# A change to a kernel

A Trainium2 kernel in Tile. Each change is traced through the code before it is run; then its result is given, and at the end why.

## The inputs

From the reference program:

~~~python
kernel_name = 'mk_gnn_ffn_d4_gnn_r16_bab3b4'
~~~

The reference program's inputs, by name, type and shape:

~~~text
x: float32 [625, 512]
src: int32 [20000]
dst: int32 [20000]
edge_attr_4: float32 [20000, 4]
edge_attr_8: float32 [20000, 8]
L0_gnn_W1: float32 [512, 512]
L0_gnn_b1: float32 [512]
L0_gnn_W2: float32 [512, 512]
L0_gnn_b2: float32 [512]
L0_ffn_Ws: float32 [512, 8]
L0_ffn_bs: float32 [8]
L0_ffn_W1: float32 [8, 512, 128]
L0_ffn_b1: float32 [8, 128]
L0_ffn_W2: float32 [8, 128, 512]
L0_ffn_b2: float32 [8, 512]
L1_gnn_W_up0: float32 [128, 128]
L1_gnn_W_up1: float32 [128, 128]
L1_gnn_W_mlp1: float32 [8, 64]
L1_gnn_W_mlp2: float32 [64, 64]
L1_gnn_W_mlp3: float32 [64, 64]
L1_gnn_W_mlp4: float32 [64, 512]
L1_gnn_W_out0: float32 [256, 128]
L1_gnn_W_out1: float32 [256, 128]
L1_ffn_W1: float32 [128, 512]
L1_ffn_b1: float32 [128]
L1_ffn_W2: float32 [128, 128]
L1_ffn_b2: float32 [128]
L1_ffn_W3: float32 [512, 128]
L1_ffn_b3: float32 [512]
L2_gnn_W: float32 [512, 1024]
L2_gnn_b: float32 [512]
L2_ffn_W_ih: float32 [4, 2048, 512]
L2_ffn_W_hh: float32 [4, 2048, 512]
L2_ffn_b_ih: float32 [4, 2048]
L2_ffn_b_hh: float32 [4, 2048]
L2_ffn_W_sel: float32 [4, 1536]
L2_ffn_b_sel: float32 [4]
L3_gnn_W_l: float32 [512, 512]
L3_gnn_b_l: float32 [512]
L3_gnn_W_r: float32 [512, 512]
L3_gnn_gamma: float32 [512]
L3_gnn_beta: float32 [512]
L3_ffn_w_q: float32 [512, 512]
L3_ffn_keys: float32 [8, 256, 2, 32]
L3_ffn_weight_down_embed: float32 [4096, 512]
L3_ffn_weight_up_embed: float32 [4096, 512]
~~~

## The kernel

This version passes the check below. Parts that the changes do not touch are left out, as marked.

~~~python
import math
from contextlib import ExitStack
import concourse.bass as bass
import concourse.tile as tile
from concourse import mybir
from concourse.bass import ds
from concourse.masks import make_identity
from concourse._compat import with_exitstack
F32 = mybir.dt.float32
BF16 = mybir.dt.bfloat16
F16 = mybir.dt.float16
I32 = mybir.dt.int32
U32 = mybir.dt.uint32
AF = mybir.ActivationFunctionType
ALU = mybir.AluOpType
AX = mybir.AxisListType
PSUM = bass.MemoryType.PSUM
DRAM = bass.MemoryType.DRAM
PE = mybir.EngineType.PE
DVE = mybir.EngineType.DVE
N = 625
D = 512
P = 125
NT = N // P
# ... lines 25 to 27 left out
EG = 4
NG = EJ // EG
# ... lines 30 to 32 left out
IGFO = [0, 2, 1, 3]
@with_exitstack
def kernel_body(ctx: ExitStack, tc: tile.TileContext, a: dict, out: bass.AP):
    nc = tc.nc
    keep = ctx.enter_context(tc.tile_pool(name="keep", bufs=1))
    dram = ctx.enter_context(tc.tile_pool(name="dram", bufs=1, space=DRAM))
    def rows_of(ap, n):
        return bass.AP(tensor=ap.tensor, offset=ap.offset, ap=[[0, P], [1, n]])
    x = keep.tile([P, NT, D], F32, name="x")
    nc.sync.dma_start(x, a["x"].rearrange("(t p) d -> p t d", p=P))
    ident = keep.tile([128, 128], F32, name="ident")
    make_identity(nc, ident)
    ones = keep.tile([128, 128], F32, name="ones")
# ... lines 46 to 52 stand in the diff
    icnt = keep.tile([P, NT], F32, name="icnt")
    def layernorm(pool, n, xs, nt):
        rows = xs.shape[0]
# ... lines 56 to 85 left out
    with tc.tile_pool(name="w0", bufs=1) as w0:
# ... lines 87 to 106 left out
        with tc.tile_pool(name="ab1", bufs=1) as ab1, tc.tile_pool(name="ab", bufs=4) as ab:
# ... lines 108 to 113 left out
            nc.gpsimd.iota(nodes, pattern=[[1, N]], base=0, channel_multiplier=0,
                           allow_small_or_imprecise_dtypes=True)
# ... lines 116 to 121 left out
                        hd = ab.tile([P, w], F16, name="hd")
# ... lines 123 to 131 left out
            pc = psum.tile([P, NT], F32, name="cnt")
# ... lines 133 to 149 left out
                    ps = psum.tile([P, D], F32, name="mm")
# ... lines 151 to 162 left out
                ps = psum.tile([P, P], F32, name="mm")
# ... lines 164 to 175 left out
                ps = psum.tile([P, 8], F32, name="cnt")
# ... lines 177 to 179 left out
                mx = l0w.tile([P, 1], F32, name="mx")
# ... lines 181 to 202 left out
                    ps = psum.tile([P, D], F32, name="mm")
# ... lines 204 to 209 left out
    with tc.tile_pool(name="l1", bufs=1) as l1:
# ... lines 211 to 231 left out
        nc.gpsimd.iota(nodes, pattern=[[1, N]], base=0, channel_multiplier=0,
                       allow_small_or_imprecise_dtypes=True)
# ... lines 234 to 248 left out
                ps = psum.tile([P, 4, 128], F32, name="mm")
# ... lines 250 to 272 left out
            fl = l1u.tile([1, 3, NT], F32, name="fl")
# ... lines 274 to 305 left out
        with tc.tile_pool(name="ed", bufs=1) as ed, \
# ... lines 307 to 321 left out
            with tc.tile_critical(), ExitStack() as sems:
                te, ac, ve, gp = nc.tensor, nc.scalar, nc.vector, nc.gpsimd
                h3w = h3T.rearrange("p g e -> p (g e)")
                def semaphore(name):
                    return sems.enter_context(nc.semaphore(f"l1_{name}"))
                def take(engine, sem, n):
                    engine.wait_ge(sem, n).then_inc(sem, -n)
# ... lines 329 to 340 left out
                    gp.inc_swdge_sem([g2d[v]], [16], mode="add")
# ... lines 342 to 438 left out
                def sums(i, v, n):
                    for k in range(2):
# ... lines 441 to 443 left out
                        mm.wait_op(d2p if k else a2p, n, "sem-ge").then_inc(p2d_s if k else p2a, 1)
                te.sem_inc(p2d_s, 2)
                te.sem_inc(p2a, 2)
                for i in range(NT):
# ... lines 448 to 477 left out
                    mm.then_inc(p2e, 1)
# ... lines 479 to 490 left out
                ps = psum.tile([P, 4, 128], F32, name="mm")
# ... lines 492 to 498 left out
    with tc.tile_pool(name="w2", bufs=1) as w2:
        whh = w2.tile([128, 4 * 8192], F32, name="whh")
        steps = N - 1
        dt = 1.0 / steps
        with tc.tile_pool(name="rk", bufs=1) as rk, tc.tile_pool(name="rkw", bufs=3) as rkw:
# ... lines 504 to 548 left out
            df, big = (rk.tile([128, steps], F32, name=n) for n in ("df", "big"))
            cnt = rk.tile([128, 1], F32, name="moved")
            flag = rk.tile([1, 1], I32, name="flag")
            with tc.tile_pool(name="rkps", bufs=1, space=PSUM) as psum:
                p2, p1 = ([psum.tile([128, 512], F32, name=f"{n}{i}") for i in range(3)]
                          for n in ("p2", "p1"))
                pf = psum.tile([1, 1], F32, name="pf")
                with tc.tile_critical(), ExitStack() as sems:
                    te, ac, ve = nc.tensor, nc.scalar, nc.vector
                    three = [PE, mybir.EngineType.Activation, DVE]
                    class Channel:
                        def __init__(self, name, reader):
                            self.sem = sems.enter_context(nc.semaphore(name))
                            self.reader, self.n = reader, 0
                        def mark(self, ins):
                            ins.then_inc(self.sem, 1)
                            self.n += 1
                            return self, self.n
                    def after(ins, token):
                        return ins.wait_op(token[0].sem, token[1], "sem-ge") if token else ins
                    def wait(engine, token):
                        return engine.wait_ge(token[0].sem, token[1])
# ... lines 571 to 579 left out
                    with nc.body("rk_sweep", valid_engines=three):
                        ready = [None] * 3
                        for old, new in ((vs[0], vs[1]), (vs[1], vs[0])):
# ... lines 583 to 589 left out
                            for s in range(4):
# ... lines 591 to 620 left out
                                elif s == 3:
# ... lines 622 to 629 left out
                                    for ch in chunks:
# ... lines 631 to 634 left out
                                        ready[ch] = d2a.mark(wait(ve, t))
                                if check and s == 0:
                                    dd = d2d.mark(after(ve.tensor_tensor(
                                        df, df, df, ALU.mult), dd))
                                elif check and s == 1:
                                    dd = d2p.mark(after(ve.scalar_tensor_tensor(
                                        big, big, 2.0 ** -40, df, ALU.max, ALU.is_lt,
                                        accum_out=cnt), dd))
# ... lines 643 to 646 left out
                        d2p.mark(wait(ve, dd))
                        ready = d2a.mark(wait(ve, dd))
                        for c in channels:
                            c.reader.wait_ge(c.sem, c.n).then_inc(c.sem, -c.n)
# ... lines 651 to 654 left out
            with tc.tile_pool(name="rkps2", bufs=2, space=PSUM) as psum:
# ... lines 656 to 663 left out
                nc.gpsimd.iota(tdt, pattern=[[1, N]], base=0, channel_multiplier=0,
                               allow_small_or_imprecise_dtypes=True)
                nc.vector.tensor_scalar(tdt, tdt, dt, None, ALU.mult)
                for t in range(NT):
                    ps = psum.tile([P, D], F32, name="mm")
# ... lines 669 to 671 left out
        with tc.tile_pool(name="l2", bufs=1) as l2, tc.tile_pool(name="l2w", bufs=2) as l2w, \
                tc.tile_pool(name="l2ps", bufs=2, space=PSUM) as psum:
            wT = l2.tile([128, 2 * NC, D], F32, name="wT")
            nc.sync.dma_start(wT, a["L2_gnn_WT"].rearrange("(c p) d -> p c d", p=128))
            br = l2.tile([1, D], F32, name="br")
            nc.sync.dma_start(br, a["L2_gnn_b"].unsqueeze(0))
            for s in range(4):
                nc.sync.dma_start(whh[:, s * 8192:(s + 1) * 8192], a["L2_ffn_W_hhT"][s])
            n = l2.tile([P, NT, D], F32, name="n")
            nT = l2.tile([128, NC, N], F32, name="nT")
            gT = l2.tile([128, NC, N], F32, name="gT")
# ... lines 683 to 697 stand in the diff
                    tc.tile_pool(name="gxps0", bufs=2, space=PSUM) as psum:
                n = gxn.tile([P, NT, D], F32, name="n")
                layernorm(gxn, n, x, NT)
                transposed(psum, nT, n)
            with tc.tile_pool(name="gxw", bufs=2) as gxw, \
                    tc.tile_pool(name="gxps", bufs=3, space=PSUM) as psum:
# ... lines 704 to 710 left out
                    ps = psum.tile([P, 4], F32, name="sel")
                    product(ps, [(nT[:, c, tok(t)], wsx[:, c, :]) for c in range(NC)])
                    nc.vector.tensor_tensor(lx[:, t, 0:4], ps, bsel, ALU.add)
                nc.sync.dma_start(xl.rearrange("(t p) s -> p t s", p=P), lx)
# ... lines 715 to 718 left out
                nc.vector.tensor_tensor(bi, bi, bh, ALU.add)
                for cb in range(16):
                    wih = gxw.tile([128, NC, 512], F32, name="wih")
# ... lines 722 to 728 stand in the diff
                            ps = psum.tile([128, w], F32, name="mm")
# ... lines 730 to 915 stand in the diff
        wr = l3.tile([128, NC, D], F32, name="wr")
        nc.sync.dma_start(wr, a["L3_gnn_W_rT"].rearrange("(c p) d -> p c d", p=128))
        bgb = l3.tile([128, 3, NC], F32, name="bgb")
        for i, name in enumerate(("b_l", "gamma", "beta")):
# ... lines 920 to 925 left out
        nc.sync.dma_start(wdT, a["L3_ffn_downT"].rearrange("(c p) k -> p c k", p=128))
        wu = l3.tile([128, 2, D], F32, name="wu")
# ... lines 928 to 935 stand in the diff
                    nc.tensor.transpose(ps[:, b, :], hall[:, tok(t), b], ident)
                xv = x[:, t, :].rearrange("p (j b q) -> p b j q", j=4, b=4)
# ... lines 938 to 943 stand in the diff
            layernorm(l3w, n, x, NT)
            transposed(psum, nT, n)
            aggregated(psum, gT, n)
            hT = l3g.tile([128, NC, N], F32, name="hT")
            st = l3g.tile([128, NC, 2, 6], F32, name="st")
            mv = l3g.tile([128, NC, 2], F32, name="mv")
# ... lines 950 to 971 left out
                ps = psum.tile([P, NC, 128], F32, name="mm")
# ... lines 973 to 976 left out
        with tc.tile_pool(name="pr", bufs=1) as pr, tc.tile_pool(name="prw", bufs=2) as prw, \
                tc.tile_pool(name="prps", bufs=2, space=PSUM) as psum:
# ... lines 979 to 990 left out
            for t in range(NT):
# ... lines 992 to 997 left out
                for h in range(8):
                    r0, hc = (h % 4) * 32, h // 4
# ... lines 1000 to 1061 left out
    whh = g["L2_ffn_W_hh"].reshape(4, 4, 4, 128, 4, 4, 32)[:, IGFO]
# ... lines 1063 to 1067 left out
    sel = g["L2_ffn_W_sel"]
    hc = np.zeros((128, 8, 8), sel.dtype)
# ... lines 1070 to 1092 left out
~~~

## The check

Each version is built for the chip and then run in the instruction-level simulator with its race detector on. The run must end, and the outputs must be finite and agree with the reference within bounds. A version can fail by a data race, a semaphore race, a deadlock, NaN or inf, wrong values, a read of memory that it has not written, or a refusal by the build. The simulator fills memory that was never written with NaN and refuses most reads of bytes that still belong to an earlier tile. Tile gives a tile its slot at its first write; tiles of one tag take their slots in the order in which the code first writes them, while other ready work may be reordered; a deadlock over slots is found when the kernel is built.

## Change 1, to the kernel above

~~~diff
--- before.py
+++ after.py
@@ -46,7 +46,10 @@
     nc.vector.memset(ones, 1.0)
     eps = keep.tile([128, 1], F32, name="eps")
     nc.vector.memset(eps, LN_EPS)
-    adj = keep.tile([P, NT, N], F32, name="adj")
+    adjm = keep.tile([128, NT * N], F32, name="adj")
+    adj = adjm[:P].rearrange("p (t n) -> p t n", t=NT)
+    adj_d = dram.tile([P, NT * N], F32, name="adj_d")
+    hall = adjm[:, 0:4 * N].rearrange("p (t b) -> p t b", b=4)
     src_i = keep.tile([P, EJ], I32, name="src_i")
     nc.sync.dma_start(src_i, a["srcT"])
     dst_f = keep.tile([P, EJ], F32, name="dst_f")
@@ -683,15 +686,15 @@
             layernorm(l2w, n, x, NT)
             transposed(psum, nT, n)
             aggregated(psum, gT, n)
+            nc.sync.dma_start(adj_d, adjm[:P])
             for t in range(NT):
                 ps = psum.tile([P, D], F32, name="mm")
                 product(ps, [(nT[:, c, tok(t)], wT[:, c, :]) for c in range(NC)]
                         + [(gT[:, c, tok(t)], wT[:, NC + c, :]) for c in range(NC)]
                         + [(ones[:1, :P], br)])
                 nc.vector.tensor_tensor(x[:, t, :], x[:, t, :], ps, ALU.add)
-        gx = dram.tile([128, 64, N], F32, name="gx")
+        gx = dram.tile([128, 16, N, 4], F32, name="gx")
         xl = dram.tile([N, 8], F32, name="xl")
-        hd = dram.tile([128, N, 4], F32, name="hd")
         with tc.tile_pool(name="gxk", bufs=1) as gxk:
             nT = gxk.tile([128, NC, N], F32, name="nT")
             with tc.tile_pool(name="gxn", bufs=1) as gxn, \
@@ -722,7 +725,7 @@
                     nc.sync.dma_start(
                         wih, a["L2_ffn_W_ihT"][:, cb * 512:(cb + 1) * 512].rearrange(
                             "(c p) q -> p c q", p=128))
-                    go = gxw.tile([128, 4, N], F32, name="go")
+                    go = gxw.tile([128, N, 4], F32, name="go")
                     for b in range(4):
                         col = bi[:, cb * 4 + b:cb * 4 + b + 1]
                         for o, w in HALVES:
@@ -730,186 +733,407 @@
                             product(ps, [(wih[:, c, b * 128:(b + 1) * 128], nT[:, c, o:o + w])
                                          for c in range(NC)])
                             if o == 0:
-                                nc.vector.tensor_scalar(go[:, b, o:o + w], ps, col, None, ALU.add)
+                                nc.vector.tensor_scalar(go[:, o:o + w, b], ps, col, None, ALU.add)
                             else:
-                                nc.scalar.activation(go[:, b, o:o + w], ps, AF.Identity, bias=col)
-                    nc.scalar.dma_start(gx[:, cb * 4:(cb + 1) * 4, :], go)
+                                nc.scalar.activation(go[:, o:o + w, b], ps, AF.Identity, bias=col)
+                    nc.scalar.dma_start(gx[:, cb], go)
+        M, LC, CH = 8, (N - 1) // 8, 6
         with tc.tile_pool(name="ls", bufs=1) as ls, \
                 tc.tile_pool(name="lsps", bufs=1, space=PSUM) as psum:
-            lu = 24
-            xb = ls.tile([128, 8 * (N - 1)], F32, name="xb")
-            nc.sync.dma_start(xb, bass.AP(tensor=xl.tensor, offset=xl.offset + 8,
-                                          ap=[[0, 128], [1, 8 * (N - 1)]]))
+            xr = ls.tile([128, 8 * LC], F32, name="xr")
+            nc.vector.memset(xr, 0.0)
+            nc.sync.dma_start(xr[0:M], bass.AP(tensor=xl.tensor, offset=xl.offset + 8,
+                                          ap=[[8 * LC, M], [1, 8 * LC]]))
             wsel = ls.tile([128, 8, 8], F32, name="wsel")
             nc.sync.dma_start(wsel, a["L2_ffn_W_selhc"])
-            ring = ls.tile([128, 64, 2 * lu], F32, name="ring")
-            hring = ls.tile([128, 2 * lu, 4], F32, name="hring")
-            cc = ls.tile([128, 9], F32, name="cc")
-            ff = ls.tile([128, 8], F32, name="ff")
+            ring = ls.tile([128, 2, 16, M, CH, 4], F32, name="ring")
+            seen = ls.tile([128, LC // CH, 2, 4 * M], F32, name="seen")
+            cc = ls.tile([128, 8 * M + 1], F32, name="cc")
+            cs = cc[:, 1:8 * M + 1].rearrange("p (k m two) -> p k m two", k=4, two=2)[:, :, :, 0]
+            ff = ls.tile([128, 8 * M], F32, name="ff")
             nc.vector.memset(ff, 0.0)
-            hc = ls.tile([128, 4], F32, name="hc")
+            hh = ls.tile([128, 4, 2 * M], F32, name="hh")
+            hm = ls.tile([128, 4, 4, 2 * M], F32, name="hm")
+            nc.vector.memset(hh, 0.0)
+            nc.vector.memset(hm, 0.0)
+            h = hh[:, :, 0:M]
             col = {n: ls.tile([128, w], F32, name=n) for n, w in
-                   (("tig", 256), ("tf", 128), ("to", 128), ("gig", 8), ("gf", 4), ("go", 4),
-                    ("si", 4), ("tg", 4), ("tc", 4), ("so", 4))}
-            mx = ls.tile([1, 8], F32, name="mx")
-            ix = ls.tile([1, 8], U32, name="ix")
-            pl = psum.tile([1, 512], F32, name="pl")
+                   (("tig", 256), ("tf", 128), ("to", 128), ("gig", 8 * M), ("gf", 4 * M),
+                    ("go", 4 * M), ("si", 4 * M), ("tg", 4 * M), ("tc", 4 * M), ("so", 4 * M))}
+            mbx = ls.tile([128, 4, 4, M], F32, name="mbx")
+            hot_m = ls.tile([128, M], F32, name="hot_m")
+            gm = ls.tile([128, 16, 4, M], F32, name="gm")
+            g2 = ls.tile([128, 2, 16 * M], F32, name="g2")
+            gs = ls.tile([128, 16 * M], F32, name="gs")
+            mx = ls.tile([M, 8], F32, name="mx")
+            ix = ls.tile([M, 8], U32, name="ix")
+            ix_f = ls.tile([M, 1], F32, name="ix_f")
+            md = ls.tile([M, 4, M], F32, name="md")
+            cnt = ls.tile([1, 8], F32, name="cnt")
+            nc.vector.memset(cnt, -1.0)
+            hx, hi = ls.tile([1, 8], F32, name="hx"), ls.tile([1, 8], U32, name="hi")
+            hi_f = ls.tile([1, 1], F32, name="hi_f")
+            fl = ls.tile([1, 8], I32, name="fl")
+            state = ls.tile([128, 4 * M + 8], F32, name="state")
+            df = ls.tile([128, 2, 4 * M], F32, name="df")
+            big = ls.tile([128, 2, 4 * M], F32, name="big")
+            nc.vector.memset(big, 0.0)
+            moved = ls.tile([128, 1], F32, name="moved")
+            nc.vector.memset(moved, 1.0)
+            flag = ls.tile([1, 1], I32, name="flag")
+            cell = ls.tile([M, 4, M], F32, name="cell")
+            nc.gpsimd.iota(cell, pattern=[[1, 4], [0, M]], base=0, channel_multiplier=0,
+                           allow_small_or_imprecise_dtypes=True)
+            cell0 = ls.tile([1, 4], F32, name="cell0")
+            nc.gpsimd.iota(cell0, pattern=[[1, 4]], base=0, channel_multiplier=0,
+                           allow_small_or_imprecise_dtypes=True)
+            cell1 = ls.tile([1, 4], F32, name="cell1")
+            nc.gpsimd.iota(cell1, pattern=[[1, 4]], base=1, channel_multiplier=0,
+                           allow_small_or_imprecise_dtypes=True)
+            cold = ls.tile([1, 4], F32, name="cold")
+            nc.vector.tensor_scalar(cold, cell0, 0.0, None, ALU.is_gt)
+            nc.vector.tensor_tensor(cold, cold, cell1, ALU.mult)
+            pl = psum.tile([M, 8], F32, name="pl")
+            mb = psum.tile([128, 4, M], F32, name="mb")
+            pcnt = psum.tile([1, 1], F32, name="pcnt")
             pig = psum.tile([128, 512], F32, name="pig")
             pf = psum.tile([128, 512], F32, name="pf")
             po = psum.tile([128, 512], F32, name="po")
             for t in (pig, pf, po):
                 nc.vector.memset(t, 0.0)
-            g0 = ls.tile([128, 16], F32, name="g0")
-            nc.sync.dma_start(g0, gx[:, 0:16, 0])
-            nc.scalar.activation(col["si"], g0[:, 0:4], AF.Sigmoid)
-            nc.scalar.activation(col["tg"], g0[:, 4:8], AF.Tanh)
-            nc.vector.tensor_tensor(cc[:, 1:9:2], col["si"], col["tg"], ALU.mult)
-            nc.scalar.activation(col["tc"], cc[:, 1:9:2], AF.Tanh)
-            nc.scalar.activation(col["so"], g0[:, 12:16], AF.Sigmoid)
-            nc.vector.tensor_tensor(hc, col["so"], col["tc"], ALU.mult)
-            h0 = ls.tile([128, 4], F32, name="h0")
-            nc.vector.tensor_copy(h0, hc)
-            nc.sync.dma_start(hd[:, 0, :], h0)
+            g0 = ls.tile([128, 4, 4], F32, name="g0")
+            nc.sync.dma_start(g0, gx[:, 0:4, 0, :])
+            c0, h0 = ls.tile([128, 4], F32, name="c0"), ls.tile([128, 4], F32, name="h0")
+            s3 = [ls.tile([128, 4], F32, name=f"s3{i}") for i in range(3)]
+            nc.scalar.activation(s3[0], g0[:, 0, :], AF.Sigmoid)
+            nc.scalar.activation(s3[1], g0[:, 1, :], AF.Tanh)
+            nc.vector.tensor_tensor(c0, s3[0], s3[1], ALU.mult)
+            nc.scalar.activation(s3[1], c0, AF.Tanh)
+            nc.scalar.activation(s3[2], g0[:, 3, :], AF.Sigmoid)
+            nc.vector.tensor_tensor(h0, s3[1], s3[2], ALU.mult)
+            nc.vector.tensor_copy(hall[:, 0, :], h0)
+            nc.vector.tensor_copy(cs, c0.unsqueeze(2).to_broadcast([128, 4, M]))
+            nc.vector.tensor_copy(h, h0.unsqueeze(2).to_broadcast([128, 4, M]))
             with tc.tile_critical(), ExitStack() as sems:
                 def semaphore(name):
-                    return sems.enter_context(nc.semaphore(name))
-                p2d, d2a, a2d, d2d = (semaphore(n) for n in ("p2d", "d2a", "a2d", "d2d"))
-                d2p_h, d2p_s, a2p = (semaphore(n) for n in ("d2p_h", "d2p_s", "a2p"))
-                filled, freed = ([semaphore(f"{n}{i}") for i in range(2)]
-                                 for n in ("filled", "freed"))
+                    return sems.enter_context(nc.semaphore(f"ls_{name}"))
                 def take(engine, sem, n):
                     engine.wait_ge(sem, n).then_inc(sem, -n)
+                p2d, d2a, a2d, d2d, a2p, d2g, g2d, g2g = (semaphore(n) for n in (
+                    "p2d", "d2a", "a2d", "d2d", "a2p", "d2g", "g2d", "g2g"))
+                d2p_h, d2p_m, d2p_f, d2p_o = (semaphore(f"d2p_{n}") for n in "hmfo")
+                p2d_e, d2p_e, d2a_e, d2g_e, d2s_e = (semaphore(f"{n}_e") for n in (
+                    "p2d", "d2p", "d2a", "d2g", "d2s"))
+                freed, filled, landed = (semaphore(n) for n in ("freed", "filled", "landed"))
+                def back(engine, go_on, half, first, second, end):
+                    if half == 0:
+                        engine.br_eq(go_on, 0, on_true=end, on_false=second)
+                    else:
+                        engine.br_ne(go_on, 0, on_true=first, on_false=end)
                 te = nc.tensor
-                at = te.alloc_register("lstm_at")
-                sel = te.alloc_register("lstm_sel")
-                def gates(c, dst, o, w, ks):
+                at, left, last_r, hot_r, go_on = (te.alloc_register(f"ls_{n}") for n in (
+                    "at", "left", "last", "hot", "go_on"))
+                in_c = [te.alloc_register(f"ls_in{c}") for c in range(4)]
+                only = [PE]
+                def gates(c, lhs, dst, o, w, ks, first, last):
+                    mms = []
                     for k in ks:
                         for j in range(4):
                             p0 = c * 8192 + (k * 4 + j) * 512 + o
-                            last = te.matmul(dst[32 * j:32 * j + 1, 0:w], hc[:, k:k + 1],
-                                             whh[:, p0:p0 + w], start=(k == 0), stop=(k == 3), tile_position=(0, 32 * j))
-                    return last
+                            mms.append(te.matmul(
+                                dst[32 * j:32 * j + 2 * M, 0:w], lhs[:, k, :], whh[:, p0:p0 + w],
+                                start=(first and k == 0), stop=(last and k == 3),
+                                tile_position=(0, 32 * j)))
+                    return mms
                 te.reg_mov(at, 0)
-                te.reg_mov(sel, 0)
-                only = [PE]
-                nc.br("lstm_begin1", engines=only)
+                te.reg_mov(left, CH)
+                te.reg_mov(hot_r, 0)
+                nc.br("ls_hot1", engines=only)
                 for c in range(1, 4):
-                    with nc.body(f"lstm_begin{c}", valid_engines=only):
-                        te.br_eq(sel, c, on_true=f"lstm_arm{c}",
-                                 on_false=f"lstm_begin{c + 1}" if c < 3 else "lstm_arm0")
+                    with nc.body(f"ls_hot{c}", valid_engines=only):
+                        te.br_eq(hot_r, c, on_true=f"ls_arm{c}",
+                                 on_false=f"ls_hot{c + 1}" if c < 3 else "ls_arm0")
                 for c in range(4):
-                    with nc.body(f"lstm_arm{c}", valid_engines=only):
-                        step = te.snap(at, min_val=0, max_val=8 * (N - 2))
-                        te.matmul(pl[0:1, 0:8], ident[:, 0:1], xb[:, ds(step, 8)], start=True,
-                                  stop=False)
+                    with nc.body(f"ls_arm{c}", valid_engines=only):
+                        step = te.snap(at, min_val=0, max_val=8 * (LC - 1))
+                        te.matmul(pl, ident[:, 0:M], xr[:, ds(step, 8)], start=True, stop=False)
                         for k in range(4):
-                            mm = te.matmul(pl[0:1, 0:8], cc[:, 2 * k + 1:2 * k + 2],
-                                           wsel[:, 4 + k, :], start=False, stop=False)
+                            mm = te.matmul(pl, cs[:, k, :], wsel[:, 4 + k, :], start=False,
+                                           stop=False)
                             if k == 0:
                                 mm.wait_op(a2p, 1, "sem-ge")
                         for k in range(4):
-                            mm = te.matmul(pl[0:1, 0:8], hc[:, k:k + 1], wsel[:, k, :],
-                                           start=False, stop=(k == 3))
+                            mm = te.matmul(pl, h[:, k, :], wsel[:, k, :], start=False,
+                                           stop=(k == 3))
                             if k == 0:
                                 mm.wait_op(d2p_h, 1, "sem-ge")
                         mm.then_inc(p2d, 1)
-                        gates(c, pig, 0, 256, range(3))
-                        te.reg_load(sel, ix[0:1, 0:1]).wait_op(d2p_s, 1, "sem-ge").then_inc(p2d, 1)
-                        te.br_ne(sel, c, on_true="lstm_other", on_false=f"lstm_go{c}")
-                    with nc.body(f"lstm_go{c}", valid_engines=only):
-                        gates(c, pig, 0, 256, (3,)).then_inc(p2d, 1)
-                        gates(c, pf, 256, 128, range(4)).then_inc(p2d, 1)
-                        gates(c, po, 384, 128, range(4)).then_inc(p2d, 1)
-                        take(te, d2p_s, 1)
-                        take(te, d2p_h, 1)
-                        take(te, a2p, 1)
-                        te.reg_add(at, at, 8)
-                        te.br_lt(at, 8 * (N - 1), on_true=f"lstm_arm{c}", on_false=f"lstm_out{c}")
-                    with nc.body(f"lstm_out{c}", valid_engines=only):
-                        te.br("lstm_end")
-                with nc.body("lstm_other", valid_engines=only):
-                    for j in range(4):
-                        te.matmul(pig[32 * j:32 * j + 1, 0:8], hc[:, 3:4], whh[:, 0:8],
-                                  start=False, stop=True, tile_position=(0, 32 * j))
-                    te.br_lt(sel, 2, on_true="lstm_01", on_false="lstm_23")
-                for lo in (0, 2):
-                    with nc.body(f"lstm_{lo}{lo + 1}", valid_engines=only):
-                        te.br_eq(sel, lo, on_true=f"lstm_to{lo}", on_false=f"lstm_to{lo + 1}")
-                    for c in (lo, lo + 1):
-                        with nc.body(f"lstm_to{c}", valid_engines=only):
-                            gates(c, pig, 0, 256, range(3))
-                            te.br(f"lstm_go{c}")
-                nc.switch_bb("lstm_end")
+                        gates(c, hh, pig, 0, 256, (0, 1), True, False)
+                        te.matmul(mb.rearrange("p c m -> p (c m)"), ones[0:M, :],
+                                  md.rearrange("p c m -> p (c m)"), start=True, stop=True).wait_op(
+                            d2p_m, 1, "sem-ge").then_inc(p2d, 1)
+                        gates(c, hh, pig, 0, 256, (2,), True, False)
+                        gates(c, hh, pf, 256, 128, range(3), True, False)
+                        te.reg_load(last_r, fl[0:1, 4:5]).wait_op(d2p_f, 1, "sem-ge")
+                        te.br_eq(last_r, 0, on_true=f"ls_alone{c}", on_false=f"ls_more{c}")
+                    with nc.body(f"ls_alone{c}", valid_engines=only):
+                        for dst, o, w, ks in ((pig, 0, 256, (3,)), (pf, 256, 128, (3,)),
+                                              (po, 384, 128, range(4))):
+                            gates(c, hh, dst, o, w, ks, True, True)[-1].then_inc(p2d, 1)
+                        te.br("ls_step")
+                    with nc.body(f"ls_more{c}", valid_engines=only):
+                        for dst, o, w, ks in ((pig, 0, 256, (3,)), (pf, 256, 128, (3,)),
+                                              (po, 384, 128, range(4))):
+                            gates(c, hh, dst, o, w, ks, True, False)
+                        for k in range(4):
+                            te.reg_load(in_c[k], fl[0:1, k:k + 1])
+                        te.wait_ge(d2p_o, 1)
+                        te.br("ls_if0")
+                for c in range(4):
+                    nxt = f"ls_if{c + 1}" if c < 3 else "ls_step"
+                    with nc.body(f"ls_if{c}", valid_engines=only):
+                        te.br_eq(in_c[c], 0, on_true=nxt, on_false=f"ls_which{c}")
+                    with nc.body(f"ls_which{c}", valid_engines=only):
+                        te.br_eq(in_c[c], last_r, on_true=f"ls_last{c}", on_false=f"ls_add{c}")
+                    with nc.body(f"ls_add{c}", valid_engines=only):
+                        for dst, o, w in ((pig, 0, 256), (pf, 256, 128), (po, 384, 128)):
+                            gates(c, hm[:, c], dst, o, w, range(4), False, False)
+                        te.br(nxt)
+                    with nc.body(f"ls_last{c}", valid_engines=only):
+                        for dst, o, w in ((pig, 0, 256), (pf, 256, 128), (po, 384, 128)):
+                            gates(c, hm[:, c], dst, o, w, range(4), False, True)[-1].then_inc(p2d, 1)
+                        te.br("ls_step")
+                with nc.body("ls_step", valid_engines=only):
+                    for sem in (d2p_h, d2p_m, d2p_f, d2p_o, a2p):
+                        take(te, sem, 1)
+                    te.reg_add(at, at, 8)
+                    te.reg_add(left, left, -1)
+                    te.br_ne(left, 0, on_true="ls_hot1", on_false="ls_chunk")
+                with nc.body("ls_chunk", valid_engines=only):
+                    te.matmul(pcnt, moved, ones[:, 0:1], start=True, stop=True).wait_op(
+                        d2p_e, 1, "sem-ge").then_inc(p2d_e, 1)
+                    te.reg_mov(left, CH)
+                    te.reg_load(go_on, flag[0:1, 0:1]).wait_op(d2p_e, 2, "sem-ge")
+                    te.reg_load(hot_r, hi[0:1, 0:1])
+                    take(te, d2p_e, 2)
+                    te.br_eq(go_on, 0, on_true="ls_end", on_false="ls_wrap")
+                with nc.body("ls_wrap", valid_engines=only):
+                    te.br_lt(at, 8 * LC, on_true="ls_hot1", on_false="ls_zero")
+                with nc.body("ls_zero", valid_engines=only):
+                    te.reg_mov(at, 0)
+                    te.br("ls_hot1")
+                nc.switch_bb("ls_end")
                 ve = nc.vector
-                own = ve.alloc_register("lstm_own")
+                hot_v, on_v, t_v, s_v, pass_v = (ve.alloc_register(f"ls_v{n}") for n in range(5))
+                only_v = [DVE]
+                hallv = hall[:, 1:N, :].rearrange("p (m r) b -> p r b m", m=M)
+                seenv = seen.rearrange("p k s n -> p (k s n)")
+                class Count:
+                    n = 0
+                def mark(ins):
+                    ins.then_inc(d2d, 1)
+                    Count.n += 1
+                    return Count.n
+                def after(ins, n, sem=None):
+                    return ins.wait_op(sem or d2d, n, "sem-ge")
+                def step(half, u):
+                    n = mark(after(ve.max(mx, pl), 5 * u + 1, p2d))
+                    n = mark(after(ve.max_index(ix, mx, pl), n))
+                    n = mark(after(ve.tensor_copy(ix_f, ix[:, 0:1]), n))
+                    after(ve.scalar_tensor_tensor(
+                        md, cell, ix_f, ident[0:M, 0:M].unsqueeze(1).to_broadcast([M, 4, M]),
+                        ALU.is_equal, ALU.mult), n).then_inc(d2p_m, 1)
+                    n = mark(after(ve.tensor_copy(
+                        mbx, mb.unsqueeze(2).to_broadcast([128, 4, 4, M])), 5 * u + 2, p2d))
+                    ve.wait_ge(d2d, n).then_inc(d2g, 1)
+                    n = mark(ve.tensor_reduce(cnt[:, 0:4], mbx[0:1, :, 0, :], AX.X, ALU.add))
+                    n = mark(after(ve.scalar_tensor_tensor(fl[:, 0:4], cnt[:, 0:4], 0.0, cold,
+                                                           ALU.is_gt, ALU.mult), n))
+                    after(ve.tensor_reduce(fl[:, 4:5], fl[:, 0:4], AX.X, ALU.max),
+                          n).then_inc(d2p_f, 1)
+                    ve.tensor_tensor(
+                        hm[:, :, :, M:2 * M], h.unsqueeze(1).to_broadcast([128, 4, 4, M]),
+                        mbx, ALU.mult).then_inc(d2p_o, 1)
+                    mark(ve.tensor_copy(hot_m, mbx.rearrange("p c g m -> p (c g m)")[:, ds(ve.snap(
+                        hot_v, min_val=0, max_val=3) * (4 * M), M)]))
+                    if u == CH - 1:
+                        n = mark(ve.max(hx, cnt))
+                        n = mark(after(ve.max_index(hi, hx, cnt), n))
+                        n = mark(after(ve.tensor_copy(hi_f, hi[:, 0:1]), n))
+                        mark(after(ve.scalar_tensor_tensor(cold, cell0, hi_f, cell1, ALU.not_equal,
+                                                           ALU.mult), n))
+                    def gate(name, acc, w, o, p):
+                        k = w // 32
+                        t, g = (col[f"{x}{name}"] for x in "tg")
+                        tv = t.rearrange("p (k r) -> p k r", r=32)
+                        hot = hot_m.bitcast(I32)
+                        n = mark(after(ve.transpose(t, acc[:, 0:w]), 5 * u + p, p2d))
+                        n = mark(after(ve.copy_predicated(
+                            tv[:, :, M:2 * M], hot.unsqueeze(1).to_broadcast([128, k, M]),
+                            tv[:, :, 0:M]), n))
+                        ins = ve.tensor_tensor(g.rearrange("p (k m) -> p k m", m=M),
+                                               tv[:, :, M:2 * M],
+                                               gs[:, o * M:(o + k) * M].rearrange(
+                                                   "p (k m) -> p k m", m=M), ALU.add)
+                        after(ins, n).then_inc(d2a, 1)
+                    ve.wait_ge(g2d, u + 1)
+                    gate("ig", pig, 256, 0, 3)
+                    gate("f", pf, 128, 8, 4)
+                    mark(after(ve.tensor_tensor(cc[:, 2:8 * M + 1:2], col["si"], col["tg"],
+                                                ALU.mult), 3 * u + 1, a2d))
+                    n = Count.n
+                    ve.wait_ge(d2d, n)
+                    after(ve.tensor_tensor_scan(cc[:, 0:8 * M], ff, cc[:, 1:8 * M + 1], 0.0,
+                                                ALU.mult, ALU.add), 3 * u + 2, a2d).then_inc(d2a, 1)
+                    gate("o", po, 128, 12, 5)
+                    flat = [col[x].rearrange("p (b m) -> p b m", m=M) for x in ("so", "tc")]
+                    after(ve.tensor_tensor(h, *flat, ALU.mult), 3 * u + 3, a2d).then_inc(d2p_h, 1)
+                    t = ve.snap(t_v, min_val=0, max_val=LC - CH)
+                    mark(ve.tensor_tensor(hallv[:, ds(t + u, 1)].rearrange("p r b m -> p (r b) m"),
+                                          *flat, ALU.mult))
                 ve.sem_inc(d2p_h, 1)
-                with ve.Fori(0, (N - 1) // (2 * lu)):
-                    for half in range(2):
-                        take(ve, filled[half], 32)
-                        with ve.Fori(half * lu, (half + 1) * lu) as r:
-                            ve.max(mx, pl[0:1, 0:8]).wait_op(p2d, 1, "sem-ge").then_inc(d2d, 1)
-                            ve.max_index(ix, mx, pl[0:1, 0:8]).wait_op(
-                                d2d, 1, "sem-ge").then_inc(d2p_s, 1)
-                            ve.reg_load(own, ix[0:1, 0:1]).wait_op(p2d, 2, "sem-ge")
-                            s = ve.snap(own, min_val=0, max_val=3)
-                            here = ring[:, :, ds(r, 1)].rearrange("p c r -> p (c r)")
-                            def gate(name, acc, w, o, p, d):
-                                t, g = col[f"t{name}"], col[f"g{name}"]
-                                ve.transpose(t, acc[:, 0:w]).wait_op(
-                                    p2d, p, "sem-ge").then_inc(d2d, 1)
-                                ve.tensor_tensor(g, t[:, 0:w:32], here[:, ds(s * 16 + o, w // 32)],
-                                                 ALU.add).wait_op(
-                                    d2d, d, "sem-ge").then_inc(d2a, 1)
-                            gate("ig", pig, 256, 0, 3, 2)
-                            ve.tensor_tensor(cc[:, 2:9:2], col["si"], col["tg"], ALU.mult).wait_op(
-                                a2d, 1, "sem-ge").then_inc(d2d, 1)
-                            gate("f", pf, 128, 8, 4, 4)
-                            ve.tensor_tensor_scan(cc[:, 0:8], ff, cc[:, 1:9], 0.0, ALU.mult,
-                                                  ALU.add).wait_op(
-                                a2d, 2, "sem-ge").then_inc(d2a, 1)
-                            gate("o", po, 128, 12, 5, 5)
-                            ve.tensor_tensor(hc, col["so"], col["tc"], ALU.mult).wait_op(
-                                a2d, 3, "sem-ge").then_inc(d2p_h, 1)
-                            ve.tensor_tensor(hring[:, ds(r, 1), :].rearrange("p r b -> p (r b)"),
-                                             col["so"], col["tc"], ALU.mult).then_inc(d2d, 1)
-                            take(ve, p2d, 5)
-                            take(ve, a2d, 3)
-                            take(ve, d2d, 6)
-                        ve.sem_inc(freed[half], 1)
+                for r, v in ((hot_v, 0), (t_v, 0), (s_v, 0), (pass_v, 0)):
+                    ve.reg_mov(r, v)
+                ve.reg_mov(on_v, 1)
+                ve.br_ne(on_v, 0, on_true="ls_v0", on_false="ls_vend")
+                for half in range(2):
+                    hs3 = state[:, 0:4 * M].rearrange("p (k m) -> p k m", m=M)
+                    with nc.body(f"ls_v{half}", valid_engines=only_v):
+                        Count.n = 0
+                        for u in range(CH):
+                            step(half, u)
+                        steps_n = Count.n
+                        ve.wait_ge(d2d, steps_n).then_inc(d2d, -steps_n)
+                        take(ve, p2d, 5 * CH)
+                        take(ve, a2d, 3 * CH)
+                        take(ve, g2d, CH)
+                        ve.br_lt(pass_v, 1, on_true=f"ls_keep{half}", on_false=f"ls_same{half}")
+                    s0 = ve.snap(s_v, min_val=0, max_val=(LC // CH - 1) * 8 * M)
+                    old = seenv[:, ds(s0, 8 * M)].rearrange("p (s k m) -> p s k m", s=2, m=M)
+                    with nc.body(f"ls_same{half}", valid_engines=only_v):
+                        s0 = ve.snap(s_v, min_val=0, max_val=(LC // CH - 1) * 8 * M)
+                        old = seenv[:, ds(s0, 8 * M)].rearrange("p (s k m) -> p s k m", s=2, m=M)
+                        d4, b4 = (t.rearrange("p s (k m) -> p s k m", m=M) for t in (df, big))
+                        Count.n = 0
+                        mark(ve.tensor_tensor(d4[:, 0], h, old[:, 0], ALU.subtract))
+                        n = mark(ve.tensor_tensor(d4[:, 1], cs, old[:, 1], ALU.subtract))
+                        mark(ve.scalar_tensor_tensor(b4[:, 1], cs, 2.0 ** -40, cs, ALU.mult,
+                                                     ALU.mult))
+                        n = mark(after(ve.tensor_tensor(df, df, df, ALU.mult), n))
+                        n = mark(after(ve.scalar_tensor_tensor(
+                            df, big, 2.0 ** -40, df, ALU.max, ALU.is_lt, accum_out=moved), n))
+                        ve.wait_ge(d2d, n).then_inc(d2d, -n)
+                        ve.br(f"ls_keep{half}")
+                    with nc.body(f"ls_keep{half}", valid_engines=only_v):
+                        s0 = ve.snap(s_v, min_val=0, max_val=(LC // CH - 1) * 8 * M)
+                        old = seenv[:, ds(s0, 8 * M)].rearrange("p (s k m) -> p s k m", s=2, m=M)
+                        Count.n = 0
+                        mark(ve.tensor_copy(old[:, 0], h))
+                        n = mark(ve.tensor_copy(old[:, 1], cs))
+                        ve.wait_ge(d2d, n).then_inc(d2d, -n)
+                        ve.reg_add(t_v, t_v, CH)
+                        ve.reg_add(s_v, s_v, 8 * M)
+                        ve.br_lt(t_v, LC, on_true=f"ls_tell{half}", on_false=f"ls_pass{half}")
+                    with nc.body(f"ls_pass{half}", valid_engines=only_v):
+                        Count.n = 0
+                        for state_of, first in ((h, h0), (cs, c0)):
+                            n = mark(ve.tensor_copy(hs3, state_of))
+                            ve.wait_ge(d2d, n)
+                            mark(ve.tensor_copy(state_of[:, :, 1:M], hs3[:, :, 0:M - 1]))
+                            n = mark(ve.tensor_copy(state_of[:, :, 0:1], first.unsqueeze(2)))
+                        ve.wait_ge(d2d, n).then_inc(d2d, -n)
+                        ve.reg_mov(t_v, 0)
+                        ve.reg_mov(s_v, 0)
+                        ve.reg_add(pass_v, pass_v, 1)
+                        ve.br(f"ls_tell{half}")
+                    with nc.body(f"ls_tell{half}", valid_engines=only_v):
+                        ve.sem_inc(d2p_e, 1)
+                        ve.tensor_copy(flag, pcnt).wait_op(p2d_e, 1, "sem-ge").then_inc(d2d, 1)
+                        ve.wait_ge(d2d, 1).then_inc(d2p_e, 1)
+                        for sem in (d2a_e, d2g_e, d2s_e):
+                            ve.sem_inc(sem, 1)
+                        take(ve, d2d, 1)
+                        take(ve, p2d_e, 1)
+                        ve.reg_load(on_v, flag[0:1, 0:1])
+                        ve.reg_load(hot_v, hi[0:1, 0:1])
+                        back(ve, on_v, half, "ls_v0", "ls_v1", "ls_vend")
+                nc.switch_bb("ls_vend")
                 ac = nc.scalar
+                on_a = ac.alloc_register("ls_on_a")
+                only_a = [mybir.EngineType.Activation]
                 ac.sem_inc(a2p, 1)
-                with ac.Fori(0, N - 1):
-                    ac.activation(col["si"], col["gig"][:, 0:4], AF.Sigmoid).wait_op(
-                        d2a, 1, "sem-ge")
-                    ac.activation(col["tg"], col["gig"][:, 4:8], AF.Tanh).then_inc(a2d, 1)
-                    ac.activation(ff[:, 1:8:2], col["gf"], AF.Sigmoid).wait_op(
-                        d2a, 2, "sem-ge").then_inc(a2d, 1)
-                    ac.activation(col["tc"], cc[:, 1:9:2], AF.Tanh).wait_op(
-                        d2a, 3, "sem-ge").then_inc(a2p, 1)
-                    ac.activation(col["so"], col["go"], AF.Sigmoid).wait_op(
-                        d2a, 4, "sem-ge").then_inc(a2d, 1)
-                    take(ac, d2a, 4)
+                nc.br("ls_a", engines=only_a)
+                with nc.body("ls_a", valid_engines=only_a):
+                    for u in range(CH):
+                        ac.activation(col["si"], col["gig"][:, 0:4 * M], AF.Sigmoid).wait_op(
+                            d2a, 4 * u + 1, "sem-ge")
+                        ac.activation(col["tg"], col["gig"][:, 4 * M:8 * M], AF.Tanh).then_inc(
+                            a2d, 1)
+                        ac.activation(ff[:, 1:8 * M:2], col["gf"], AF.Sigmoid).wait_op(
+                            d2a, 4 * u + 2, "sem-ge").then_inc(a2d, 1)
+                        ac.activation(col["tc"], cc[:, 1:8 * M + 1:2], AF.Tanh).wait_op(
+                            d2a, 4 * u + 3, "sem-ge").then_inc(a2p, 1)
+                        ac.activation(col["so"], col["go"], AF.Sigmoid).wait_op(
+                            d2a, 4 * u + 4, "sem-ge").then_inc(a2d, 1)
+                    take(ac, d2a, 4 * CH)
+                    take(ac, d2a_e, 1)
+                    ac.reg_load(on_a, flag[0:1, 0:1])
+                    ac.br_ne(on_a, 0, on_true="ls_a", on_false="ls_aend")
+                nc.switch_bb("ls_aend")
+                gp = nc.gpsimd
+                on_g = gp.alloc_register("ls_on_g")
+                only_g = [mybir.EngineType.Pool]
+                gp.reg_mov(on_g, 1)
+                gp.br_ne(on_g, 0, on_true="ls_g0", on_false="ls_gend")
+                for half in range(2):
+                    with nc.body(f"ls_g{half}", valid_engines=only_g):
+                        take(gp, filled, 1)
+                        for u in range(CH):
+                            ins = gp.tensor_tensor(
+                                gm, ring[:, half, :, :, u, :].rearrange("p c m b -> p c b m"),
+                                mbx.rearrange("p c g m -> p (c g) m").unsqueeze(2).to_broadcast(
+                                    [128, 16, 4, M]), ALU.mult)
+                            ins.wait_op(d2g, u + 1, "sem-ge").then_inc(g2g, 1)
+                            gv = gm.rearrange("p (c g) b m -> p c (g b m)", c=4)
+                            gp.tensor_tensor(g2, gv[:, 0:2], gv[:, 2:4], ALU.add).wait_op(
+                                g2g, 2 * u + 1, "sem-ge").then_inc(g2g, 1)
+                            gp.tensor_tensor(gs, g2[:, 0], g2[:, 1], ALU.add).wait_op(
+                                g2g, 2 * u + 2, "sem-ge").then_inc(g2d, 1)
+                        gp.wait_ge(g2g, 2 * CH).then_inc(g2g, -2 * CH)
+                        gp.sem_inc(freed, 1)
+                        take(gp, d2g, CH)
+                        take(gp, d2g_e, 1)
+                        gp.reg_load(on_g, flag[0:1, 0:1])
+                        back(gp, on_g, half, "ls_g0", "ls_g1", "ls_gend")
+                nc.switch_bb("ls_gend")
                 sy = nc.sync
-                def fill(half, first):
-                    sy.dma_start(ring[:, :, half * lu:(half + 1) * lu],
-                                 gx[:, :, ds(first, lu)]).then_inc(filled[half], 16)
-                for half in range(2):
-                    fill(half, 1 + half * lu)
-                    sy.sem_inc(filled[half], 16)
-                with sy.Fori(0, N - 4 * lu, 2 * lu) as i:
-                    for half in range(2):
-                        take(sy, freed[half], 1)
-                        sy.dma_start(hd[:, ds(i + (1 + half * lu), lu), :],
-                                     hring[:, half * lu:(half + 1) * lu, :]).then_inc(
-                            filled[half], 16)
-                        fill(half, i + (1 + (half + 2) * lu))
-                for half in range(2):
-                    take(sy, freed[half], 1)
-                    sy.dma_start(hd[:, N - (2 - half) * lu:N - (1 - half) * lu, :],
-                                 hring[:, half * lu:(half + 1) * lu, :]).then_inc(
-                        filled[half], 16)
-                for half in range(2):
-                    take(sy, filled[half], 16)
+                on_s, next_s = sy.alloc_register("ls_on_s"), sy.alloc_register("ls_next_s")
+                only_s = [mybir.EngineType.SP]
+                gxv = gx[:, :, 1:N, :].rearrange("p c (m r) b -> p c m (r b)", m=M)
+                def fill(half, r):
+                    for c in range(16):
+                        sy.dma_start(ring[:, half, c].rearrange("p m r b -> p m (r b)"),
+                                     gxv[:, c, :, ds(r, 4 * CH)]).then_inc(landed, 16)
+                    take(sy, landed, 16 * 16)
+                    sy.sem_inc(filled, 1)
+                fill(0, 0)
+                sy.reg_mov(next_s, 4 * CH)
+                sy.reg_mov(on_s, 1)
+                sy.br_ne(on_s, 0, on_true="ls_s1", on_false="ls_send")
+                for half in (1, 0):
+                    with nc.body(f"ls_s{half}", valid_engines=only_s):
+                        fill(half, sy.snap(next_s, min_val=0, max_val=4 * (LC - CH)))
+                        sy.reg_add(next_s, next_s, 4 * CH)
+                        sy.br_lt(next_s, 4 * LC, on_true=f"ls_sw{half}", on_false=f"ls_sz{half}")
+                    with nc.body(f"ls_sz{half}", valid_engines=only_s):
+                        sy.reg_mov(next_s, 0)
+                        sy.br(f"ls_sw{half}")
+                    with nc.body(f"ls_sw{half}", valid_engines=only_s):
+                        take(sy, freed, 1)
+                        take(sy, d2s_e, 1)
+                        sy.reg_load(on_s, flag[0:1, 0:1])
+                        back(sy, on_s, 1 - half, "ls_s1", "ls_s0", "ls_send")
+                nc.switch_bb("ls_send")
     with tc.tile_pool(name="l3", bufs=1) as l3:
         wl = l3.tile([128, NC, D], F32, name="wl")
         nc.sync.dma_start(wl, a["L3_gnn_W_lT"].rearrange("(c p) d -> p c d", p=128))
@@ -928,8 +1152,6 @@
         nc.sync.dma_start(wu, a["L3_ffn_up"].rearrange("(c p) d -> p c d", p=128))
         with tc.tile_pool(name="l3g", bufs=1) as l3g, tc.tile_pool(name="l3w", bufs=2) as l3w, \
                 tc.tile_pool(name="l3ps", bufs=2, space=PSUM) as psum:
-            hall = l3g.tile([128, N, 4], F32, name="hall")
-            nc.sync.dma_start(hall, hd)
             for t in range(NT):
                 ps = psum.tile([P, 4, 128], F32, name="mm")
                 for b in range(4):
@@ -938,6 +1160,7 @@
                 pv = ps.rearrange("p b (j q) -> p b j q", j=4)
                 for b in range(4):
                     nc.vector.tensor_tensor(xv[:, b], xv[:, b], pv[:, b], ALU.add)
+            nc.sync.dma_start(adjm[:P], adj_d)
             n = l3g.tile([P, NT, D], F32, name="n")
             nT = l3g.tile([128, NC, N], F32, name="nT")
             gT = l3g.tile([128, NC, N], F32, name="gT")
~~~

### Trace

1. Hunks in order.
   - `keep`: `adj` becomes a view of `adjm` [128, 3125] F32; new DRAM `adj_d`; `hall` is a [128, 625, 4] view of the same bytes.
   - l2: `adjm[:P]` is saved to `adj_d`; `gx` is laid out [128, 16, N, 4]; `hd` is gone.
   - gx: `go` is [128, N, 4].
   - ls: the sequential LSTM becomes 8 lanes of 78 steps in chunks of 6, with repeated passes. It has PSUM tiles pl, mb, pcnt, pig, pf, po, about 21 semaphores, and programs on five engines.
   - l3: `hall` is no longer loaded; `adj` is restored after the transposes.

2. Shared bytes of `adjm`. Does `hall` overwrite a live `adj`? `nc.sync.dma_start(adj_d, adjm[:P])` follows l2's `aggregated`; the first hall write, `nc.vector.tensor_copy(hall[:, 0, :], h0)`, is a later write to the same tile, so Tile orders it. The restore follows the transposes and precedes l3's `aggregated`. hall needs 2500 of 3125 elements. Rows 1 to 624 are lane m times 78 plus r, and the first pass writes them all before any stop. Closed.

3. Space. ring is 2·16·8·6·4·4 = 24576 B against 12288 before; xb (19968 B) and hring go. `seen` is 13·2·32·4 = 3328 B. The growth is covered. PSUM in this pool holds six tiles, each at most one bank. Closed.

4. Input ring. `gxv` merges (r b); SP offsets are 0, 24, ..., 288, and `br_lt(next_s, 4 * LC)` wraps at 312. Each fill has 16 DMAs of 16, and `take(sy, landed, 16 * 16)` waits for the full 256. A partial count cannot pass, as the Trainium skill requires of a DMA semaphore. Half 0 is refilled only after `freed`, which follows `gp.wait_ge(g2g, 2 * CH)`, so the reads of ring are done.

5. Tensor engine counts. Per step: pl 1, mb 2, then pig, pf, po make 5. `ls_alone` gives three increments through `[-1].then_inc`; `ls_last` gives three. At u=0 DVE waits on 1..5, at u=3 on 16..20, at u=5 on 26..30; `take(ve, p2d, 5 * CH)` removes 30. PE then waits at `d2p_e`, so no next increment can precede that take.

6. Accumulation. The j tiles write rows 32j to 32j+15, one quadrant each. pig starts at k=0 in the (0, 1) call; (2,) and (3,) add. Cold cells add with `start=False`, and hm's first M columns are zero from the memset, so hot sums are unchanged and cold sums land in rows 8..15. PE and DVE use different banks at overlap: mb is read while pig is filled. Every po read waits for its fifth increment.

7. Gate arithmetic. `transpose` puts lane m' at column 32k+m'. copy_predicated moves hot lanes into M:2M. gs is (g b m), with i,g at 0..8M, f at 8M, o at 12M, matching `gate` offsets 0, 8, 12. The scan reads cc 1..64, with odd places from `cs` and even ones from si·tg, and `ve.wait_ge(d2d, n)` stands before it. ff's even places stay 0. Values agree with the old recurrence.

8. GpSimd between cores. g2 waits `2 * u + 1`, gs waits `2 * u + 2`, as the Trainium skill demands when no barrier joins the Q7 cores. mbx is rewritten by DVE at u+1 only after `ve.wait_ge(g2d, u + 1)` of step u. gs is rewritten only after the next d2g, which DVE issues after reading it. Closed.

9. Stopping rule. Pass 0 skips `ls_same`, since pass_v is 0; moved is 1.0, so pcnt is 128 and flag is nonzero. From pass 1 on, a chunk whose lane states match the previous pass stops everything. Matching mid-pass implies matching row tails. After at most eight passes the start states are exact, so the loop ends.

10. Who reads `flag`, and is each read before the next write? `ve.tensor_copy(flag, pcnt)` runs once per chunk.
    - PE: loads after d2p_e 2, then its p2d increments gate DVE's next chunk. Ordered.
    - Scalar: loads, then its a2d increments gate the next chunk. Ordered.
    - GpSimd: loads, then g2d gates the next chunk. Ordered.
    - SP: `take(sy, d2s_e, 1)`, `sy.reg_load(on_s, flag[0:1, 0:1])`. What of SP's gates DVE's next write?

11. SP by hand. Fill(0) gives filled #0. `ls_s1` fills half 1 and gives filled #1, then takes freed #0 and d2s_e #0, then loads flag (tell 0), then `ls_s0` fills half 0 and gives filled #2. GpSimd's chunk 1 takes filled #1, which SP posted before its load of flag. DVE's tell 1 writes flag after chunk 1 and depends on p2d, a2d, g2d and p2d_e, none of which comes from SP after that load. Only chunk 2, which needs filled #2, is ordered behind it.

12. Could freed or d2s_e close it? Both run toward SP; SP returns only `filled`, one chunk ahead by design. So SP's read of flag after tell k and DVE's write of flag at tell k+1 have no ordering chain. It recurs at every chunk pair. Six steps separate them in time, so the value read would normally be right. As an ordering question it stays open in the printed code: two engines, the same four bytes, one of them writing.

13. Semaphores. d2s_e and freed can reach 2 if SP lags, but each has one incrementing engine and every take subtracts one. d2p_h has the same overlap of take and next increment, with the value sound. These are weaker than step 12.

14. Remaining places. `s0 = ve.snap(s_v, ...)` also stands outside any body, after DVE's branch out; its value is replaced inside each body. Whether the builder emits or objects to anything there is not shown, and no verdict rests on it. `hi` is read by PE and DVE before the next write; `moved` is read by PE before p2d_e. In `ls_pass`, h and cs are rewritten while PE waits on d2p_e.

15. Weighing. Arithmetic, counts, fills and termination close. The one place without a closing line is `flag` between SP's reg_load and DVE's next `tensor_copy(flag, pcnt)`. That lack of order holds on every schedule, though the accesses are far apart in time, so a detector that works by ordering should report it in the first two chunks. The forecast is a data race, with a fair chance of a pass if the detector needs closer overlap.

Verdict before the run: it fails with a data race (chance of passing: 40 in 100).

### Result

The version failed with a data race.

~~~text
RaceCondition: Single-core race (core 0)
WRITE(flag_6698) without proper synchronization with prior op READ(flag_6698) which is SP_sequencer instruction #244, but this WRITE is only synchronized with SP_sequencer instructions through #239.
Prior Instruction I-8137 :  SP TensorLoad out=[R[SP_ls_on_s]] in=[dt.int32@flag_6698_set:[[1, 1], [1, 1]]] 
Current Instruction I-7992 : DVE TensorCopy wait:S[ls_p2d_e]>=1 out=[dt.int32@flag_6698_set:[[1, 1], [1, 1]]] in=[dt.float32@pcnt_6710_set:[[1, 1], [1, 1]]]  update:S[ls_d2d]++1
~~~

## Trying a fix

Steps 10 to 12 found it: the READ is SP's `sy.reg_load(on_s, flag[0:1, 0:1])`, #244; DVE's `ve.tensor_copy(flag, pcnt)` is ordered only through SP's #239. A return from that load to DVE is needed; PE, Scalar and GpSimd already have theirs.

~~~diff
--- before.py
+++ after.py
@@ -825,5 +825,6 @@
                 p2d_e, d2p_e, d2a_e, d2g_e, d2s_e = (semaphore(f"{n}_e") for n in (
                     "p2d", "d2p", "d2a", "d2g", "d2s"))
-                freed, filled, landed = (semaphore(n) for n in ("freed", "filled", "landed"))
+                freed, filled, landed, s2d_e = (semaphore(n) for n in (
+                    "freed", "filled", "landed", "s2d_e"))
                 def back(engine, go_on, half, first, second, end):
                     if half == 0:
@@ -1049,4 +1050,5 @@
                     with nc.body(f"ls_tell{half}", valid_engines=only_v):
                         ve.sem_inc(d2p_e, 1)
+                        take(ve, s2d_e, 1)
                         ve.tensor_copy(flag, pcnt).wait_op(p2d_e, 1, "sem-ge").then_inc(d2d, 1)
                         ve.wait_ge(d2d, 1).then_inc(d2p_e, 1)
@@ -1119,4 +1121,5 @@
                 fill(0, 0)
                 sy.reg_mov(next_s, 4 * CH)
+                sy.sem_inc(s2d_e, 1)
                 sy.reg_mov(on_s, 1)
                 sy.br_ne(on_s, 0, on_true="ls_s1", on_false="ls_send")
@@ -1132,5 +1135,5 @@
                         take(sy, freed, 1)
                         take(sy, d2s_e, 1)
-                        sy.reg_load(on_s, flag[0:1, 0:1])
+                        sy.reg_load(on_s, flag[0:1, 0:1]).then_inc(s2d_e, 1)
                         back(sy, on_s, 1 - half, "ls_s1", "ls_s0", "ls_send")
                 nc.switch_bb("ls_send")
~~~

The initial count admits the first `flag` write; each later one needs the increment on SP's preceding load. That increment follows `take(sy, d2s_e, 1)`, hence DVE's earlier take of `s2d_e`, so counts cannot overlap. SP's load needs only landed fills, `freed` and the preceding tell, so no cycle forms. One extra semaphore is needed, and one count remains at exit. The chief risk is another fault that the first race hid, in later passes or in the values. Chance of passing: 75 in 100.

The patched version failed with a data race.

~~~text
RaceCondition: Single-core race (core 0)
WRITE(state_6692) without proper synchronization with prior op READ(state_6692) which is DVE instruction #4374, but this WRITE is only synchronized with DVE instructions through #4373.
Prior Instruction I-7748 : DVE TensorCopy wait:S[ls_d2d]>=1 out=[dt.float32@hh_6663_set+1:[[64, 128], [16, 4], [1, 7]]] in=[dt.float32@state_6692_set:[[40, 128], [8, 4], [1, 7]]]  update:S[ls_d2d]++1
Current Instruction I-7750 : DVE TensorCopy out=[dt.float32@state_6692_set:[[40, 128], [1, 32]]] in=[dt.float32@cc_6660_set+1:[[65, 128], [2, 32]]]  update:S[ls_d2d]++1
~~~

### A second try, on top of the first

The first fault is gone: the message no longer names `flag`, and the run now reaches `ls_pass`, where a fault it had hidden shows. READ #4374 (I-7748) is DVE's copy of `hs3[:, :, 0:M - 1]` into h, seen as `hh`. WRITE I-7750 is the second loop round's `ve.tensor_copy(hs3, state_of)`, reading `cc`. `ve.wait_ge(d2d, n)` with n = 1 confirms only the first hs3 copy, #4373; counts 2 and 3 are awaited nowhere before I-7750. The change's reuse of one `hs3` for h and cs set this off. A repair can await count 3 before the second round. A wait ending each round supplies it without more space. In `ls_same` and `ls_keep`, waits already stand before df, big and seen are rewritten.

~~~diff
--- before.py
+++ after.py
@@ -1043,4 +1043,5 @@
                             mark(ve.tensor_copy(state_of[:, :, 1:M], hs3[:, :, 0:M - 1]))
                             n = mark(ve.tensor_copy(state_of[:, :, 0:1], first.unsqueeze(2)))
+                            ve.wait_ge(d2d, n)
                         ve.wait_ge(d2d, n).then_inc(d2d, -n)
                         ve.reg_mov(t_v, 0)
~~~

After the first round DVE waits for 3, which covers the shift's read of `state`, so the second write is ordered. The second round counts 4 to 6 and the old line still removes 6, so no total changes. The wait depends only on DVE's own earlier copies and cannot deadlock. What remains unproved by a run is everything after the first pass: `ls_same`, the stop, the exit, and the final values. Those counts close on paper, which favours a pass. Chance of passing: 77 in 100.

The patched version passed the check.

The pass confirms both cures together; the `ls_pass` wait never ran without `s2d_e`, and the patched version was not run on a chip. Each of the two patches supplies a real order. DVE gives up writing `flag` before SP's previous load is done, and its copy of `cs` into `hs3` may no longer overlap the two copies that end the h round. The lanes, the repeated passes and the early stop all stay.

## Why change 1 failed

The rule for `flag` comes from the Trainium skill's architecture page: engines run in parallel and synchronize only through semaphores. A reader on another engine than the writer therefore has to send something after its load that the next write waits for, directly or through another engine. PE, ScalarE and GpSimd do so with `p2d`, `a2d` and `g2d`; the `filled` that the next chunk needs is posted before SP's load. Before the change no `flag` existed here: fixed loop counts ended every engine's program.

The second fault, hidden by the first, has its own rule. The check asks for a wait or an explicit drain between a VectorE compute instruction's read and a later one's write of the same bytes, even on one engine. A wait for 1 vouches for the first copy alone, not for the two that follow it. Before the change there was no `hs3` to use twice.

On a chip the order would likewise be missing, but SP's load is due shortly after it takes `d2s_e`, about six LSTM steps before the write. Whether a run would be harmed is unclear (not run).

The trace in hindsight. The forecast of a data race was right, and steps 10 to 12 decided it. Step 15 is false where it calls `flag` "The one place without a closing line": `hs3` in `ls_pass` was a second one. Step 14 looks at h and cs there, but not at the scratch between them.

Step 3 is false: "The growth is covered". Dropping xb and hring frees 19968 + 768 = 20736 bytes; ring grows by 12288 and `seen` adds 3328, but `xr` (2496), `gm` (2048), `hm` (1024) and `g2` (1024) bring it to 22208. The failing version was built and ran as far as the race, so space still sufficed.

Step 8 overstates its rule: the Trainium skill asks for the wait where a Q7 core reads partitions that another core wrote, and here every operand starts at partition 0, so each core reads its own.

The build did not refuse the outside `s0` of step 14. It and the `d2p_h` overlap of step 13 remain in the patched version, which passed; that overlap is safe because the later increment is ordered after the one that the wait counted. Step 15's doubt about a detector needing closer overlap is settled too.

To carry over. For a scratch tile that one engine's compute instructions reuse in a loop, trace a wait or an explicit drain between each read and the next write.
